# A change to a kernel

A Trainium2 kernel in raw Bass for eight cores. Each change is traced through the code before it is run; then its result is given, and at the end why.

## The inputs

From the reference program:

~~~python
kernel_name = 'mk_adj_resnorm_d2_adj_r2_c2de1d'
~~~

The reference program's inputs, by name, type and shape, before any split over the cores:

~~~text
x: float32 [128, 64, 512]
adj: float32 [64, 64]
L0_gnn_W_lang: float32 [512, 512]
L0_gnn_W_grav: float32 [512, 512]
L0_gnn_W_V: float32 [512, 512]
L0_gnn_W_O: float32 [512, 512]
L0_gnn_gate_logit: float32 []
L0_gnn_log_sigma: float32 []
L1_gnn_bias: float32 [512]
~~~

## The kernel

This version passes the check below. Parts that the changes do not touch are left out, as marked.

~~~python
from contextlib import ExitStack
import concourse.bass as bass
from concourse import mybir
CORES = 8
GRAPHS, NODES, DIM = 128, 64, 512
PART = 128
TOKENS = GRAPHS * NODES // CORES
BLOCK = 512
NB = TOKENS // BLOCK
TPB = BLOCK // PART
TILES = TOKENS // PART
DC = DIM // PART
# ... lines 13 to 18 left out
LANG, GRAV = 0, 1
Z_FILLS = 2 * DC
M_FILL = NB * Z_FILLS
Y_FILL = M_FILL + DC
# ... lines 23 to 31 left out
def build(nc, x, xT, w_langT, w_gravT, w_v, w_oT, small, bias, out):
# ... lines 33 to 36 left out
    with ExitStack() as ctx:
        def sb(name, shape, dt=fp32):
            return ctx.enter_context(nc.sbuf_tensor(name, shape, dt))
        def sem(name):
            return ctx.enter_context(nc.semaphore(name))
        stage = [sb(f"stage{n}", [PART, DC, DIM]) for n in range(4)]
        lang_raw, hT_raw0, grav_raw, hT_raw1 = stage
        v_raw, o_raw = lang_raw, hT_raw0
        x_in = [grav_raw, hT_raw1]
        o_blk = [v_raw, o_raw]
        def split_pair(name):
            return sb(f"{name}_hi", [PART, DC, DIM], fp32r), sb(f"{name}_lo", [PART, DC, DIM], fp32r)
        lang_hi, lang_lo = split_pair("lang")
        grav_hi, grav_lo = split_pair("grav")
        v_hi, v_lo = split_pair("v")
        o_hi, o_lo = split_pair("o")
        hT_split = [split_pair(f"hT{b}") for b in range(NB)]
        hT_hi, hT_lo = [p[0] for p in hT_split], [p[1] for p in hT_split]
        M_hi, M_lo = lang_hi, lang_lo
        zT = sb("zT", [PART, DC, 2, 2, BLOCK], fp32r)
        y_hi = [zT[:, t // 2, t % 2, 0, :] for t in range(TILES)]
        y_lo = [zT[:, t // 2, t % 2, 1, :] for t in range(TILES)]
        h1_hi = [(v_hi, v_lo)[t // TPB][:, t % TPB, :] for t in range(TILES)]
# ... lines 60 to 63 left out
        S = [sb(f"S{w}", [PART, TPB, NODES]) for w in range(2)]
# ... lines 65 to 79 left out
        adj2 = sb("adj2", [PART, NODES])
        mask = sb("mask", [PART, NODES])
        bias_b = sb("bias_b", [PART, DIM])
        gain = sb("gain", [PART, 2])
        wtmp = sb("wtmp", [PART, 4])
        neg_c = sb("neg_c", [PART, 1])
        scale = [sb(f"scale{w}", [PART, TPB]) for w in range(2)]
        sq_max = sb("sq_max", [PART, TPB])
        deg = [sb(f"deg{w}", [PART, TPB]) for w in range(2)]
        minus_half = sb("minus_half", [PART, TPB])
        st = [sb(f"st{n}", [PART, TILES, 6]) for n in range(2)]
        mv = [sb(f"mv{n}", [PART, TILES, 2]) for n in range(2)]
        var_e = [sb(f"var_e{n}", [PART, TILES]) for n in range(2)]
        neg_m = [sb(f"neg_m{n}", [PART, TILES]) for n in range(2)]
        rstd = [sb(f"rstd{n}", [PART, TILES]) for n in range(2)]
        shift = sb("shift", [PART, TILES])
        ring = [ctx.enter_context(nc.psum_tensor(f"ring{b}", [PART, BLOCK], fp32)) for b in range(4)]
        gram = [ctx.enter_context(nc.psum_tensor(f"gram{w}", [PART, TPB, 2, PART], fp32)) for w in range(2)]
        gram_bank = [gram[w][:, 2 * p:2 * p + 2, :, :].rearrange("p t l n -> p (t l n)")
                     for w in range(2) for p in range(2)]
# ... lines 100 to 114 stand in the diff
        v_loaded = [sem(f"v_loaded{c}") for c in range(DC)]
        o_loaded = [sem(f"o_loaded{c}") for c in range(DC)]
        small_loaded = sem("small_loaded")
        bias_loaded = sem("bias_loaded")
        x_loaded = [sem(f"x_loaded{b}") for b in range(NB)]
        out_stored = sem("out_stored")
        lang_hi_ready = sem("lang_hi_ready")
        split_hi = sem("split_hi")
        split_lo = sem("split_lo")
        split_lo_pool = sem("split_lo_pool")
        exps_ready = sem("exps_ready")
        dve_setup = sem("dve_setup")
        pool_setup = sem("pool_setup")
        filled = sem("filled")
        taken_hi = sem("taken_hi")
        taken_lo = sem("taken_lo")
        gram_filled = sem("gram_filled")
        lang_step = sem("lang_step")
        grav_step = sem("grav_step")
        k_step = sem("k_step")
# ... lines 135 to 158 left out
        LANG_HT0, GRAV_SPLIT = 2 * DC + 1, 3 * DC
        HI_GRAV, HI_HT1 = 2 * DC, 3 * DC
        HT0_HI = (1, 3, 4, 5)
        GRAV_HI = (2, 6, 7, 8)
        HT0_LO = (2, 5, 7, 9)
        GRAV_LO = (3, 10, 11, 12)
        NEG_C_DONE, SCALARS_DONE = 2, 4
        POOL_CONSTANTS, MASK_DONE, W1_DONE = 3, 6, 8
        def z_number(b, w, j):
            return b * Z_FILLS + w * DC + j
        def gram_number(b, w):
            return 2 * b + w
        def lang_at(b, name):
            return len(LANG_STEPS) * b + LANG_STEPS.index(name) + 1
        def grav_at(b, name):
            return len(GRAV_STEPS) * b + GRAV_STEPS.index(name) + 1
        def k_at(b, name):
            return len(K_STEPS) * b + K_STEPS.index(name) + 1
        def low_square(q, m):
            dst = KT[q * SQUARE:(q + 1) * SQUARE, :, m * SQUARE:(m + 1) * SQUARE]
            src = K_turned[m * SQUARE:(m + 1) * SQUARE, :, q % 2 * SQUARE:(q % 2 + 1) * SQUARE]
            return dst, src
        def scale_square(w, q, m):
            dst = scale_cols[w][q * SQUARE:(q + 1) * SQUARE, :, m % 2 * SQUARE:(m % 2 + 1) * SQUARE]
            return dst, scale_turned[w][m * SQUARE:(m + 1) * SQUARE, :, :]
        block = ctx.enter_context(nc.Block())
        @block.sync
        def _(sp):
            def load_first(c):
                sp.dma_start(lang_raw[:, c, :], w_langT[c * PART:(c + 1) * PART, :]).then_inc(lang_loaded[c], 16)
# ... lines 189 to 195 stand in the diff
            load_first(3)
            load_grav(1)
            load_grav(2)
            load_grav(3)
            sp.dma_start(small_in[:, :], small).then_inc(small_loaded, 16)
            for c in range(DC):
                sp.dma_start(hT_raw1[:, c, :], xT[1, c]).then_inc(hT1_loaded[c], 16)
            sp.wait_ge(split_lo, LANG_HT0)
            for c in range(DC):
                sp.dma_start(v_raw[:, c, :], w_v[c * PART:(c + 1) * PART, :]).then_inc(v_loaded[c], 16)
                sp.dma_start(o_raw[:, c, :], w_oT[c * PART:(c + 1) * PART, :]).then_inc(o_loaded[c], 16)
            sp.wait_ge(split_lo, GRAV_SPLIT)
            sp.dma_start(x_in[0][:, :, :], x_blk[0]).then_inc(x_loaded[0], 16)
            sp.dma_start(bias_b[:, :], bias.to_broadcast([PART, DIM])).then_inc(bias_loaded, 16)
            sp.wait_ge(split_lo_pool, DC)
            sp.dma_start(x_in[1][:, :, :], x_blk[1]).then_inc(x_loaded[1], 16)
            for t in range(TILES):
                if t in STORED_BY_ACT:
                    continue
                if t in OUT_ON_DVE:
                    sp.wait_ge(out_ready_dve, OUT_ON_DVE.index(t) + 1)
                else:
                    sp.wait_ge(out_ready, OUT_ON_ACT.index(t) + 1)
                sp.dma_start(out_tile[t], o[t]).then_inc(out_stored, 16)
            sp.wait_ge(out_stored, 16 * TILES)
        @block.tensor
        def _(pe):
            def three_pass(dst, terms, done):
                last = None
                for n, (a_hi, a_lo, b_hi, b_lo) in enumerate(terms):
                    pe.matmul(dst, a_hi, b_hi, start=n == 0, stop=False)
                    pe.matmul(dst, a_hi, b_lo, start=False, stop=False)
                    last = pe.matmul(dst, a_lo, b_hi, start=False, stop=n == len(terms) - 1)
                last.then_inc(done, 1)
# ... lines 230 to 239 stand in the diff
                    if b == 1 and w == 0 and j == 0:
                        pe.wait_ge(split_lo_pool, k + 1)
                    pe.matmul(fill_bank(n), w_hi[:, k, sl], hT_hi[b][:, k, :], start=k == 0, stop=False)
                    pe.matmul(fill_bank(n), w_hi[:, k, sl], hT_lo[b][:, k, :], start=False, stop=False)
# ... lines 244 to 250 stand in the diff
                if b > 0 and w == GRAV:
                    pe.wait_ge(grav_step, grav_at(b - 1, "WHOLE"))
                for k in range(DC):
                    pe.wait_ge(taken_lo, z_number(b, w, k) + 1)
                    for t in range(TPB):
                        sl = slice(t * PART, (t + 1) * PART)
                        last = pe.matmul(gram[w][:, t, :, :], zT[:, k, w, 0, sl], zT[:, k, w, :, sl],
                                         start=k == 0 and t % 2 == 0, stop=k == DC - 1, skip_group_check=True)
                last.then_inc(gram_filled, 1)
            def m_fill(i):
                n = M_FILL + i
                pe.wait_ge(taken_lo, n - DC + 1)
                if i == 0:
                    pe.wait_ge(split_lo_pool, 3 * DC)
                sl = slice(i * PART, (i + 1) * PART)
                three_pass(fill_bank(n), [(v_hi[:, k, sl], v_lo[:, k, sl], o_hi[:, k, :], o_lo[:, k, :])
                                          for k in range(DC)], filled)
            def y_fill(t):
                n = Y_FILL + t
                if t >= 2:
                    pe.wait_ge(taken_lo, n - 1)
                b, sl = t // TPB, slice(t % TPB * PART, (t % TPB + 1) * PART)
                for c in range(DC):
                    if t == 0:
                        pe.wait_ge(taken_lo, M_FILL + max(c + 1, 2))
                    pe.matmul(fill_bank(n), hT_hi[b][:, c, sl], M_hi[:, c, :], start=c == 0, stop=False)
                    pe.matmul(fill_bank(n), hT_hi[b][:, c, sl], M_lo[:, c, :], start=False, stop=False)
                    last = pe.matmul(fill_bank(n), hT_lo[b][:, c, sl], M_hi[:, c, :], start=False, stop=c == DC - 1)
                last.then_inc(filled, 1)
            def attend(t):
# ... lines 281 to 288 left out
                    return
                pe.wait_ge(kt_lo_ready, b + 1)
                pe.wait_ge(taken_lo, Y_FILL + t + 1)
                pe.matmul(dst, KT_hi[b][:, c, :], y_hi[t], start=False, stop=False, skip_group_check=True)
                pe.matmul(dst, KT_hi[b][:, c, :], y_lo[t], start=False, stop=False, skip_group_check=True)
                pe.matmul(dst, KT_lo[b][:, c, :], y_hi[t], start=False, stop=True, skip_group_check=True)\
                    .then_inc(attend_filled, 1)
            def mix(t):
                dst = mix_bank[t]
                pe.wait_ge(bias_seeded, t + 1)
                if t in WHOLE_TILES:
                    pe.wait_ge(w1_hi_ready, t + 1)
                    pe.wait_ge(h1_hi_ready, t + 1)
                    pe.matmul(dst, W1_whole[:, WHOLE_TILES.index(t), :], o[t], start=False, stop=True,
                              skip_group_check=True).then_inc(mix_filled, 1)
                    return
                pe.wait_ge(w1_lo_ready, t + 1)
                pe.wait_ge(h1_lo_ready, t + 1)
                pe.matmul(dst, W1_hi[:, t, :], h1_hi[t], start=False, stop=False, skip_group_check=True)
                pe.matmul(dst, W1_lo[:, t, :], h1_hi[t], start=False, stop=False, skip_group_check=True)
# ... lines 309 to 342 stand in the diff
            z_fill(1, LANG, 1)
            z_fill(1, LANG, 2)
            z_fill(1, LANG, 3)
            z_fill(1, GRAV, 0)
            gram_fill(1, LANG)
            z_fill(1, GRAV, 1)
            z_fill(1, GRAV, 2)
            z_fill(1, GRAV, 3)
            m_fill(0)
            gram_fill(1, GRAV)
            m_fill(1)
            m_fill(2)
            m_fill(3)
            y_fill(0)
            y_fill(1)
            attend(0)
            y_fill(2)
            attend(1)
            y_fill(3)
            attend(2)
# ... lines 363 to 380 left out
        def _(act):
            def split(raw, hi, c, loaded):
                act.wait_ge(loaded, 16)
                act.activation(hi[:, c, :], raw[:, c, :], ACT.Copy).then_inc(split_hi, 1)
            def take(n, dst):
                act.wait_ge(filled, n + 1)
                act.activation(dst, fill_bank(n), ACT.Copy).then_inc(taken_hi, 1)
            def take_z(b, w, j):
                if b > 0 and j == 0:
                    act.wait_ge(gram_filled, gram_number(b - 1, w) + 1)
                take(z_number(b, w, j), zT[:, j, w, 0, :])
            def take_m(i):
                take(M_FILL + i, M_hi[:, i, :])
            def take_y(t):
                if t == 0:
                    act.wait_ge(gram_filled, 2 * NB)
                take(Y_FILL + t, o[t] if t in WHOLE_TILES else y_hi[t])
            def scale_squares(b, w):
                if w == LANG:
                    act.wait_ge(lang_step, lang_at(b, "TURNED"))
                else:
                    act.wait_ge(grav_step, grav_at(b, "TURNED"))
                for q in range(QUADRANTS):
                    dst, src = scale_square(w, q, q)
                    act.activation(dst, src, ACT.Copy).then_inc(scale_own[w], 1)
# ... lines 406 to 421 left out
            def seed_x(t):
                if t % TPB == 0:
                    act.wait_ge(x_loaded[t // TPB], 16)
                if t < 2:
                    act.wait_ge(taken_lo, M_FILL + DC - 2 + t + 1)
                else:
                    act.wait_ge(h1_lo_ready, t - 1)
                act.activation(attend_bank[t % 2], x_tile[t], ACT.Copy).then_inc(x_seeded, 1)
            def seed_bias(t):
                if t == 0:
                    act.wait_ge(bias_loaded, 16)
                    act.wait_ge(lang_step, lang_at(1, "WHOLE"))
                elif t == 2:
                    act.wait_ge(grav_step, grav_at(1, "WHOLE"))
                elif t in (4, 5) and t + 2 not in WHOLE_TILES:
                    act.wait_ge(taken_lo, Y_FILL + t + 3)
                elif t in (4, 5):
                    act.wait_ge(taken_hi, Y_FILL + t + 3)
                elif t >= 6:
                    act.wait_ge(out_ready, OUT_ON_ACT.index(t - 6) + 1)
                act.activation(mix_bank[t], bias_b[:, :], ACT.Copy).then_inc(bias_seeded, 1)
            def h1_high(t):
                dst = o[t] if t in WHOLE_TILES else h1_hi[t]
                act.wait_ge(negated[0], t + 1)
                act.activation(dst, attend_bank[t % 2], ACT.Identity, bias=neg_m[0][:, t:t + 1])\
                    .then_inc(h1_hi_ready, 1)
# ... lines 448 to 452 left out
                act.activation(dst, W1[:, :], ACT.Copy, scale=rstd[0][:, t:t + 1]).then_inc(w1_hi_ready, 1)
            def out_tile_norm(t):
                act.wait_ge(shifted, t + 1)
                act.activation(o[t], mix_bank[t], ACT.Identity, bias=shift[:, t:t + 1],
                               scale=rstd[1][:, t:t + 1]).then_inc(out_ready, 1)
            def store_tile(t):
                act.wait_ge(out_ready, OUT_ON_ACT.index(t) + 1)
                act.dma_start(out_tile[t], o[t]).then_inc(out_stored, 16)
            def gate_exponentials():
                act.wait_ge(small_loaded, 16)
                act.activation(wtmp[:, 0:1], gate_in, ACT.Exp, scale=-1.0).then_inc(exps_ready, 1)
                act.activation(wtmp[:, 1:2], sigma_in, ACT.Exp, scale=-2.0).then_inc(exps_ready, 1)
            split(hT_raw0, hT_hi[0], 0, hT0_loaded[0])
            split(grav_raw, grav_hi, 0, grav_loaded[0])
            split(hT_raw0, hT_hi[0], 1, hT0_loaded[1])
            split(hT_raw0, hT_hi[0], 2, hT0_loaded[2])
            split(hT_raw0, hT_hi[0], 3, hT0_loaded[3])
            split(grav_raw, grav_hi, 1, grav_loaded[1])
            split(grav_raw, grav_hi, 2, grav_loaded[2])
            gate_exponentials()
# ... lines 473 to 508 stand in the diff
            seed_bias(1)
            take_m(1)
            take_m(2)
            seed_bias(2)
            seed_bias(3)
# ... lines 514 to 522 stand in the diff
            w1_high(0)
            take_y(2)
            seed_x(2)
            h1_high(1)
            take_y(3)
# ... lines 528 to 535 stand in the diff
            h1_high(3)
            take_y(5)
# ... lines 538 to 547 stand in the diff
            out_tile_norm(1)
            seed_x(7)
            take_y(7)
            seed_bias(5)
            seed_bias(6)
            h1_high(6)
            w1_high(6)
            seed_bias(7)
            h1_high(7)
            w1_high(7)
            out_tile_norm(2)
            out_tile_norm(3)
            out_tile_norm(4)
            out_tile_norm(5)
            out_tile_norm(6)
            store_tile(6)
        @block.vector
        def _(dve):
# ... lines 566 to 573 stand in the diff
                dve.wait_ge(split_hi, n)
                dve.tensor_tensor(lo[:, c, :], raw[:, c, :], hi[:, c, :].bitcast(fp32), ALU.subtract)\
                    .then_inc(split_lo, 1)
            def take(n, hi, lo):
                dve.wait_ge(taken_hi, n + 1)
                dve.tensor_tensor(lo, fill_bank(n), hi.bitcast(fp32), ALU.subtract).then_inc(taken_lo, 1)
            def take_z(b, w, j):
                take(z_number(b, w, j), zT[:, j, w, 0, :], zT[:, j, w, 1, :])
            def take_m(i):
                take(M_FILL + i, M_hi[:, i, :], M_lo[:, i, :])
            def take_y(t):
                take(Y_FILL + t, y_hi[t], y_lo[t])
            def gate_and_width():
                dve.wait_ge(exps_ready, 2)
                dve.tensor_scalar(wtmp[:, 2:3], wtmp[:, 0:1], 1.0, None, ALU.add).then_inc(dve_setup, 1)
                dve.tensor_scalar(neg_c[:, :], wtmp[:, 1:2], -0.5, None, ALU.mult).then_inc(dve_setup, 1)
                dve.wait_ge(dve_setup, 1)
                dve.reciprocal(gain[:, 0:1], wtmp[:, 2:3]).then_inc(dve_setup, 1)
                dve.wait_ge(dve_setup, 3)
# ... lines 593 to 599 left out
            def turn_gram(b, w):
                dve.wait_ge(gram_filled, gram_number(b, w) + 1)
                for g in range(2):
                    rows = slice(g * NODES, (g + 1) * NODES)
                    dve.transpose(turned[w][rows, :, :], gram[w][rows, :, 1, rows]).then_inc(step[w], 1)
            def sum_gram(b, w):
                dve.wait_ge(step[w], at[w](b, "TURN_B"))
                for q in range(QUADRANTS):
                    g, rows = q // 2, slice(q * SQUARE, (q + 1) * SQUARE)
                    for c in range(2):
                        mirror = slice((2 * g + c) * SQUARE, (2 * g + c + 1) * SQUARE)
                        cols, turned_cols = slice(c * SQUARE, (c + 1) * SQUARE), slice(
# ... lines 612 to 614 left out
            def whole_gram(b, w):
                dve.wait_ge(step[w], at[w](b, "SUM"))
                for g in range(2):
                    rows = slice(g * NODES, (g + 1) * NODES)
                    dve.tensor_tensor(S[w][rows, :, :], gram[w][rows, :, 1, rows], S[w][rows, :, :], ALU.add)\
                        .then_inc(step[w], 1)
            def diagonal(b, w):
                if b == 0:
                    dve.wait_ge(small_loaded, 16)
                dve.wait_ge(step[w], at[w](b, "WHOLE"))
                dve.tensor_tensor(D[w][:, :, :], S[w][:, :, :], eye_b, ALU.mult).then_inc(step[w], 1)
            def squares(b, w):
                dve.wait_ge(step[w], at[w](b, "DIAG"))
                dve.reduce_sum(scale[w][:, :], D[w][:, :, :], AX.X).then_inc(step[w], 1)
# ... lines 629 to 631 left out
            def column_factors(b, w):
                dve.wait_ge(step[w], at[w](b, "TURNED"))
                for q in range(QUADRANTS):
                    dst, src = scale_square(w, q, q ^ 1)
                    dve.tensor_copy(dst, src).then_inc(scale_off[w], 1)
# ... lines 637 to 639 left out
            def lang_squares_max(b):
                dve.wait_ge(lang_step, lang_at(b, "SQ"))
                dve.tensor_scalar(sq_max[:, :], scale[LANG][:, :], EPS * EPS, None, ALU.max).then_inc(lang_step, 1)
            def lang_positive(b):
                if b == 0:
                    dve.wait_ge(pool_setup, MASK_DONE)
                dve.wait_ge(lang_step, lang_at(b, "DIAG"))
                dve.scalar_tensor_tensor(S[LANG][:, :, :], S[LANG][:, :, :], 0.0, mask_t, ALU.max, ALU.mult)\
                    .then_inc(lang_step, 1)
            def lang_turn_norms(b):
                dve.wait_ge(rnorm_ready, b + 1)
                turn_scale(b, LANG)
# ... lines 652 to 663 left out
            def grav_rows(b):
                dve.scalar_tensor_tensor(S[GRAV][:, :, :], S[GRAV][:, :, :], -2.0, over_cols(scale[GRAV]),
                                         ALU.mult, ALU.add).then_inc(grav_step, 1)
# ... lines 667 to 689 left out
            def scale_kernel(b, w):
                dve.wait_ge(step[w], at[w](b, "FACTOR"))
                dve.tensor_tensor(S[w][:, :, :], S[w][:, :, :], over_cols(deg[w]), ALU.mult).then_inc(step[w], 1)
# ... lines 693 to 696 left out
            def turn_weights(b):
                dve.wait_ge(k_step, k_at(b, "K_SUM"))
                if b > 0:
                    dve.wait_ge(kt_diag, QUADRANTS * b)
                dve.transpose(K_turned[:, :, :], K[:, :, :]).then_inc(k_step, 1)
# ... lines 702 to 708 left out
            def kt_low(b):
                dve.wait_ge(kt_hi_ready, b + 1)
                dve.tensor_tensor(KT_lo[b][:, :, :], KT[:, :, :], KT_hi[b][:, :, :].bitcast(fp32), ALU.subtract)\
                    .then_inc(kt_lo_ready, 1)
            def residual_sums(t):
                dve.wait_ge(attend_filled, t + 1)
                dve.bn_stats(st[0][:, t, :], attend_bank[t % 2]).then_inc(sums[0], 1)
# ... lines 716 to 718 left out
            def mean_variance(n, t):
                dve.wait_ge(sums[n], t + 1)
                dve.bn_aggr(mv[n][:, t, :], st[n][:, t, :]).then_inc(moments[n], 1)
            def negate_mean(n, t):
                dve.wait_ge(moments[n], t + 1)
                dve.tensor_scalar(neg_m[n][:, t:t + 1], mv[n][:, t, 0:1], -1.0, None, ALU.mult)\
                    .then_inc(negated[n], 1)
            def guard_variance(n, t):
                dve.wait_ge(moments[n], t + 1)
                dve.tensor_scalar(var_e[n][:, t:t + 1], mv[n][:, t, 1:2], LN_EPS, None, ALU.add)\
                    .then_inc(guarded[n], 1)
            def h1_low(t):
                dve.wait_ge(h1_hi_ready, t + 1)
                dve.scalar_tensor_tensor(h1_lo[t], attend_bank[t % 2], neg_m[0][:, t:t + 1], h1_hi[t].bitcast(fp32),
                                         ALU.add, ALU.subtract).then_inc(h1_lo_ready, 1)
            def w1_low(t):
                dve.wait_ge(w1_hi_ready, t + 1)
                dve.scalar_tensor_tensor(W1_lo[:, t, :], W1[:, :], rstd[0][:, t:t + 1], W1_hi[:, t, :].bitcast(fp32),
                                         ALU.mult, ALU.subtract).then_inc(w1_lo_ready, 1)
            def out_tile_norm(t):
# ... lines 739 to 747 stand in the diff
            split(hT_raw0, hT_hi[0], hT_lo[0], 1, HT0_HI[1])
            lang_high(2)
            lang_low(2)
            split(hT_raw0, hT_hi[0], hT_lo[0], 2, HT0_HI[2])
            lang_high(3)
            lang_low(3)
            split(hT_raw0, hT_hi[0], hT_lo[0], 3, HT0_HI[3])
            split(grav_raw, grav_hi, grav_lo, 1, GRAV_HI[1])
            split(grav_raw, grav_hi, grav_lo, 2, GRAV_HI[2])
            gate_and_width()
            split(grav_raw, grav_hi, grav_lo, 3, GRAV_HI[3])
            take_z(0, LANG, 0)
            take_z(0, LANG, 1)
            take_z(0, LANG, 2)
# ... lines 762 to 795 stand in the diff
            degrees_max(0, GRAV)
            degrees_inverse(0, LANG)
            degrees_inverse(0, GRAV)
            row_factors(0, LANG)
            row_factors(0, GRAV)
            scale_kernel(0, LANG)
# ... lines 802 to 853 stand in the diff
            residual_sums(1)
# ... lines 855 to 876 stand in the diff
            mean_variance(1, 0)
            mix_sums(1)
            h1_low(3)
            take_y(5)
            w1_low(3)
            residual_sums(4)
            mean_variance(0, 4)
            negate_mean(0, 4)
            guard_variance(0, 4)
            guard_variance(1, 0)
# ... lines 887 to 892 stand in the diff
            mean_variance(0, 5)
# ... lines 894 to 900 stand in the diff
            h1_low(5)
            w1_low(5)
            mean_variance(1, 3)
            negate_mean(1, 2)
            guard_variance(1, 3)
            negate_mean(1, 3)
            residual_sums(6)
            mean_variance(0, 6)
            guard_variance(0, 6)
            negate_mean(0, 6)
            mix_sums(4)
            residual_sums(7)
            mean_variance(0, 7)
            guard_variance(0, 7)
# ... lines 915 to 922 stand in the diff
            mean_variance(1, 6)
            negate_mean(1, 5)
            guard_variance(1, 6)
            negate_mean(1, 6)
            mix_sums(7)
            mean_variance(1, 7)
            guard_variance(1, 7)
            out_tile_norm(7)
        @block.gpsimd
        def _(pool):
            def split(raw, hi, lo, c, n):
                pool.wait_ge(split_hi, n + 1)
                pool.tensor_tensor(lo[:, c, :], raw[:, c, :], hi[:, c, :].bitcast(fp32), ALU.subtract)\
                    .then_inc(split_lo_pool, 1)
            def masks_and_mix_weights():
                pool.wait_ge(pool_setup, POOL_CONSTANTS)
                pool.wait_ge(small_loaded, 16)
                pool.tensor_tensor(mask[:, :], adj_in, eye, ALU.mult).then_inc(pool_setup, 1)
                pool.tensor_tensor(adj2[:, :], adj_in, adj_in, ALU.mult).then_inc(pool_setup, 1)
                pool.wait_ge(pool_setup, POOL_CONSTANTS + 2)
                pool.tensor_tensor(mask[:, :], adj_in, mask[:, :], ALU.subtract).then_inc(pool_setup, 1)
                for g in range(2):
                    rows = slice(g * NODES, (g + 1) * NODES)
# ... lines 946 to 951 left out
            def inverse_deviation(n, t):
                sl = slice(t, t + 1)
                pool.wait_ge(guarded[n], t + 1)
                pool.tensor_tensor(rstd[n][:, sl], var_e[n][:, sl], minus_half[:, 0:1], ALU.pow)\
                    .then_inc(ln_step[n], 1)
            def out_shift(t):
                sl = slice(t, t + 1)
                pool.wait_ge(negated[1], t + 1)
                pool.wait_ge(ln_step[1], t + 1)
                pool.tensor_tensor(shift[:, sl], neg_m[1][:, sl], rstd[1][:, sl], ALU.mult).then_inc(shifted, 1)
# ... lines 962 to 965 left out
            split(hT_raw1, hT_hi[1], hT_lo[1], 0, HI_GRAV + 0)
            split(hT_raw1, hT_hi[1], hT_lo[1], 1, HI_GRAV + 1)
            split(hT_raw1, hT_hi[1], hT_lo[1], 2, HI_GRAV + 2)
            split(hT_raw1, hT_hi[1], hT_lo[1], 3, HI_GRAV + 3)
            split(v_raw, v_hi, v_lo, 0, HI_HT1 + 0)
            split(o_raw, o_hi, o_lo, 0, HI_HT1 + 1)
            split(v_raw, v_hi, v_lo, 1, HI_HT1 + 2)
            split(o_raw, o_hi, o_lo, 1, HI_HT1 + 3)
            split(v_raw, v_hi, v_lo, 2, HI_HT1 + 4)
            split(o_raw, o_hi, o_lo, 2, HI_HT1 + 5)
            split(v_raw, v_hi, v_lo, 3, HI_HT1 + 6)
            split(o_raw, o_hi, o_lo, 3, HI_HT1 + 7)
            inverse_norms(0)
            inverse_norms(1)
            inverse_deviation(0, 0)
            inverse_deviation(0, 1)
            inverse_deviation(0, 2)
            inverse_deviation(0, 3)
            inverse_deviation(0, 4)
# ... lines 985 to 992 stand in the diff
            out_shift(3)
# ... lines 994 to 1001 stand in the diff
            inverse_deviation(1, 7)
def kernel(x, adj, L0_gnn_W_lang, L0_gnn_W_grav, L0_gnn_W_V, L0_gnn_W_O, L0_gnn_gate_logit,
           L0_gnn_log_sigma, L1_gnn_bias):
    import numpy as np
    import concourse.bacc as bacc
    from concourse.bass_utils import run_bass_kernel_spmd
    x = np.ascontiguousarray(x).reshape(CORES, TOKENS, DIM)
    xT = np.ascontiguousarray(x.reshape(CORES, NB, BLOCK, DC, PART).transpose(0, 1, 3, 4, 2))
    two = PART // NODES
    scalars = [np.full((PART, 1), np.asarray(v).reshape(()), dtype=np.float32)
               for v in (L0_gnn_gate_logit, L0_gnn_log_sigma)]
    shared = {
        "w_langT": np.ascontiguousarray(np.asarray(L0_gnn_W_lang).T),
        "w_gravT": np.ascontiguousarray(np.asarray(L0_gnn_W_grav).T),
        "w_v": np.ascontiguousarray(L0_gnn_W_V),
        "w_oT": np.ascontiguousarray(np.asarray(L0_gnn_W_O).T),
        "small": np.concatenate([np.tile(np.eye(NODES, dtype=np.float32), (two, 1)), np.tile(np.asarray(adj), (two, 1)),
                                 *scalars], axis=1),
        "bias": np.ascontiguousarray(L1_gnn_bias).reshape(1, DIM),
    }
    arrays = [{"x": x[c], "xT": xT[c], **shared} for c in range(CORES)]
# ... lines 1023 to 1025 left out
    aps["out"] = nc.dram_tensor("out", (TOKENS, DIM), mybir.dt.float32, kind="ExternalOutput").ap()
    build(nc, **aps)
    res = run_bass_kernel_spmd(nc, arrays, core_ids=list(range(CORES)))
    return np.concatenate([res.results[c]["out"] for c in range(CORES)]).reshape(GRAPHS, NODES, DIM)
~~~

## The check

Each version is built for the chip and then run in the instruction-level simulator with its race detector on. The run must end, and the outputs must be finite and agree with the reference within bounds. A version can fail by a data race, a semaphore race, a deadlock, NaN or inf, wrong values, a read of memory that it has not written, or a refusal by the build. The simulator fills memory that was never written with NaN and refuses most reads of bytes that still belong to an earlier tile.

## Change 1, to the kernel above

~~~diff
--- before.py
+++ after.py
@@ -100,15 +100,16 @@
         mix_bank = gram_bank + [ring[0][:, :], ring[1][:, :]] + gram_bank[:2]
         attend_bank = [ring[2][:, :], ring[3][:, :]]
         def fill_bank(n):
-            if n in (DC, DC + 1):
-                return gram_bank[2 + n - DC]
+            if DC <= n < Z_FILLS:
+                return gram_bank[n - DC]
             if n >= Y_FILL:
                 return ring[(n - Y_FILL) % 2][:, :]
             return ring[n % 4][:, :]
         def bank_before(n):
-            earlier = [m for m in range(n) if m not in (DC, DC + 1) and m % 4 == n % 4]
+            earlier = [m for m in range(n) if not DC <= m < Z_FILLS and m % 4 == n % 4]
             return earlier[-1]
-        lang_loaded = [sem(f"lang_loaded{c}") for c in range(DC)]
+        lang_loaded_half = [sem(f"lang_loaded_half{h}") for h in range(2)]
+        lang_loaded = [None] + [sem(f"lang_loaded{c}") for c in range(1, DC)]
         hT0_loaded = [sem(f"hT0_loaded{c}") for c in range(DC)]
         grav_loaded = [sem(f"grav_loaded{c}") for c in range(DC)]
         hT1_loaded = [sem(f"hT1_loaded{c}") for c in range(DC)]
@@ -189,7 +190,11 @@
                 sp.dma_start(hT_raw0[:, c, :], xT[0, c]).then_inc(hT0_loaded[c], 16)
             def load_grav(c):
                 sp.dma_start(grav_raw[:, c, :], w_gravT[c * PART:(c + 1) * PART, :]).then_inc(grav_loaded[c], 16)
-            load_first(0)
+            half = DIM // 2
+            sp.dma_start(hT_raw0[:, 0, :], xT[0, 0]).then_inc(hT0_loaded[0], 16)
+            for h in range(2):
+                sp.dma_start(lang_raw[:, 0, h * half:(h + 1) * half], w_langT[0:PART, h * half:(h + 1) * half])\
+                    .then_inc(lang_loaded_half[h], 16)
             load_grav(0)
             load_first(1)
             load_first(2)
@@ -230,10 +235,10 @@
             def z_fill(b, w, j):
                 n = z_number(b, w, j)
                 w_hi, w_lo = ((lang_hi, lang_lo), (grav_hi, grav_lo))[w]
-                if n not in (DC, DC + 1):
+                if b > 0:
                     pe.wait_ge(taken_lo, bank_before(n) + 1)
                 sl = slice(j * PART, (j + 1) * PART)
-                begun = n in (DC, DC + 1)
+                begun = b == 0
                 for k in range(1 if begun else 0, DC):
                     if b == 0 and j == 0:
                         pe.wait_ge(split_lo, GRAV_LO[k])
@@ -244,7 +249,7 @@
                     last = pe.matmul(fill_bank(n), w_lo[:, k, sl], hT_hi[b][:, k, :], start=False, stop=k == DC - 1)
                 last.then_inc(filled, 1)
             def gram_fill(b, w):
-                if b == 0 and w == GRAV:
+                if b == 0 and w == LANG:
                     pe.wait_ge(taken_lo, DC + 2)
                 if b > 0 and w == LANG:
                     pe.wait_ge(lang_step, lang_at(b - 1, "WHOLE"))
@@ -309,34 +314,45 @@
                 pe.matmul(dst, W1_hi[:, t, :], h1_lo[t], start=False, stop=True, skip_group_check=True)\
                     .then_inc(mix_filled, 1)
             def first_z():
-                for k in range(DC):
-                    pe.wait_ge(lang_hi_ready, k + 1)
+                def column(j):
+                    return slice(j * PART, (j + 1) * PART)
+                pe.wait_ge(split_hi, HT0_HI[0])
+                for h in range(2):
+                    pe.wait_ge(lang_hi_ready, h + 1)
+                    for j in (2 * h, 2 * h + 1):
+                        pe.matmul(fill_bank(j), lang_hi[:, 0, column(j)], hT_hi[0][:, 0, :], start=True, stop=False)
+                    pe.wait_ge(split_lo, 1)
+                    for j in (2 * h, 2 * h + 1):
+                        pe.matmul(fill_bank(j), lang_hi[:, 0, column(j)], hT_lo[0][:, 0, :], start=False, stop=False)
+                pe.wait_ge(split_lo, 2)
+                for j in range(DC):
+                    pe.matmul(fill_bank(j), lang_lo[:, 0, column(j)], hT_hi[0][:, 0, :], start=False, stop=False)
+                pe.wait_ge(split_lo, GRAV_LO[0])
+                for j in range(DC):
+                    bank = fill_bank(z_number(0, GRAV, j))
+                    pe.matmul(bank, grav_hi[:, 0, column(j)], hT_hi[0][:, 0, :], start=True, stop=False)
+                    pe.matmul(bank, grav_hi[:, 0, column(j)], hT_lo[0][:, 0, :], start=False, stop=False)
+                    pe.matmul(bank, grav_lo[:, 0, column(j)], hT_hi[0][:, 0, :], start=False, stop=False)
+                for k in range(1, DC):
+                    pe.wait_ge(lang_hi_ready, k + 2)
                     pe.wait_ge(split_hi, HT0_HI[k])
                     for j in range(DC):
-                        sl = slice(j * PART, (j + 1) * PART)
-                        pe.matmul(fill_bank(j), lang_hi[:, k, sl], hT_hi[0][:, k, :], start=k == 0, stop=False)
+                        pe.matmul(fill_bank(j), lang_hi[:, k, column(j)], hT_hi[0][:, k, :], start=False, stop=False)
                     pe.wait_ge(split_lo, HT0_LO[k])
                     for j in range(DC):
-                        sl = slice(j * PART, (j + 1) * PART)
-                        pe.matmul(fill_bank(j), lang_hi[:, k, sl], hT_lo[0][:, k, :], start=False, stop=False)
-                        last = pe.matmul(fill_bank(j), lang_lo[:, k, sl], hT_hi[0][:, k, :], start=False, stop=k == DC - 1)
+                        pe.matmul(fill_bank(j), lang_hi[:, k, column(j)], hT_lo[0][:, k, :], start=False, stop=False)
+                        last = pe.matmul(fill_bank(j), lang_lo[:, k, column(j)], hT_hi[0][:, k, :], start=False,
+                                         stop=k == DC - 1)
                         if k == DC - 1:
                             last.then_inc(filled, 1)
-                    if k == 0:
-                        pe.wait_ge(split_lo, GRAV_LO[0])
-                        for j in range(2):
-                            bank, sl = fill_bank(z_number(0, GRAV, j)), slice(j * PART, (j + 1) * PART)
-                            pe.matmul(bank, grav_hi[:, 0, sl], hT_hi[0][:, 0, :], start=True, stop=False)
-                            pe.matmul(bank, grav_hi[:, 0, sl], hT_lo[0][:, 0, :], start=False, stop=False)
-                            pe.matmul(bank, grav_lo[:, 0, sl], hT_hi[0][:, 0, :], start=False, stop=False)
             pe.wait_ge(pool_setup, 1)
             for n in range(WARM_UP):
                 pe.matmul(ring[0][:, 0:PART], KT[:, 0, :], KT[:, 0, :], start=True, stop=True)
             first_z()
             z_fill(0, GRAV, 0)
             z_fill(0, GRAV, 1)
+            z_fill(0, GRAV, 2)
             gram_fill(0, LANG)
-            z_fill(0, GRAV, 2)
             z_fill(0, GRAV, 3)
             z_fill(1, LANG, 0)
             gram_fill(0, GRAV)
@@ -473,36 +489,36 @@
             split(grav_raw, grav_hi, 3, grav_loaded[3])
             split(hT_raw1, hT_hi[1], 0, hT1_loaded[0])
             split(hT_raw1, hT_hi[1], 1, hT1_loaded[1])
+            split(hT_raw1, hT_hi[1], 2, hT1_loaded[2])
             take_z(0, LANG, 0)
             take_z(0, LANG, 1)
             take_z(0, LANG, 2)
             take_z(0, LANG, 3)
-            split(hT_raw1, hT_hi[1], 2, hT1_loaded[2])
             split(hT_raw1, hT_hi[1], 3, hT1_loaded[3])
+            split(v_raw, v_hi, 0, v_loaded[0])
             take_z(0, GRAV, 0)
-            split(v_raw, v_hi, 0, v_loaded[0])
             split(o_raw, o_hi, 0, o_loaded[0])
+            split(v_raw, v_hi, 1, v_loaded[1])
             take_z(0, GRAV, 1)
-            split(v_raw, v_hi, 1, v_loaded[1])
             split(o_raw, o_hi, 1, o_loaded[1])
             split(v_raw, v_hi, 2, v_loaded[2])
+            take_z(0, GRAV, 2)
             split(o_raw, o_hi, 2, o_loaded[2])
             split(v_raw, v_hi, 3, v_loaded[3])
-            take_z(0, GRAV, 2)
             split(o_raw, o_hi, 3, o_loaded[3])
             take_z(0, GRAV, 3)
             take_z(1, LANG, 0)
-            scale_squares(0, LANG)
             take_z(1, LANG, 1)
             take_z(1, LANG, 2)
+            scale_squares(0, GRAV)
             take_z(1, LANG, 3)
-            scale_squares(0, GRAV)
+            scale_squares(0, LANG)
+            take_z(1, GRAV, 0)
             exponentials(0)
-            take_z(1, GRAV, 0)
             take_z(1, GRAV, 1)
             kt_squares(0)
+            take_z(1, GRAV, 2)
             kt_high(0)
-            take_z(1, GRAV, 2)
             take_z(1, GRAV, 3)
             take_m(0)
             seed_bias(0)
@@ -514,9 +530,9 @@
             seed_x(0)
             scale_squares(1, GRAV)
             take_m(3)
+            seed_x(1)
+            take_y(0)
             scale_squares(1, LANG)
-            take_y(0)
-            seed_x(1)
             exponentials(1)
             take_y(1)
             h1_high(0)
@@ -528,8 +544,8 @@
             w1_high(1)
             seed_x(3)
             kt_squares(1)
+            h1_high(2)
             kt_high(1)
-            h1_high(2)
             take_y(4)
             w1_high(2)
             seed_x(4)
@@ -538,10 +554,10 @@
             w1_high(3)
             seed_x(5)
             h1_high(4)
+            take_y(6)
             w1_high(4)
-            take_y(6)
+            seed_bias(4)
             seed_x(6)
-            seed_bias(4)
             out_tile_norm(0)
             h1_high(5)
             w1_high(5)
@@ -566,8 +582,12 @@
             def lang_high(c):
                 dve.wait_ge(lang_loaded[c], 16)
                 dve.tensor_copy(lang_hi[:, c, :], lang_raw[:, c, :]).then_inc(lang_hi_ready, 1)
+            def lang_high_part(h):
+                part = slice(h * DIM // 2, (h + 1) * DIM // 2)
+                dve.wait_ge(lang_loaded_half[h], 16)
+                dve.tensor_copy(lang_hi[:, 0, part], lang_raw[:, 0, part]).then_inc(lang_hi_ready, 1)
             def lang_low(c):
-                dve.wait_ge(lang_hi_ready, c + 1)
+                dve.wait_ge(lang_hi_ready, c + 2)
                 dve.tensor_tensor(lang_lo[:, c, :], lang_raw[:, c, :], lang_hi[:, c, :].bitcast(fp32), ALU.subtract)\
                     .then_inc(split_lo, 1)
             def split(raw, hi, lo, c, n):
@@ -739,9 +759,10 @@
                 dve.wait_ge(ln_step[1], t + 1)
                 dve.tensor_scalar(o[t], mix_bank[t], mv[1][:, t, 0:1], rstd[1][:, t:t + 1],
                                   ALU.subtract, ALU.mult).then_inc(out_ready_dve, 1)
-            lang_high(0)
+            lang_high_part(0)
+            split(hT_raw0, hT_hi[0], hT_lo[0], 0, HT0_HI[0])
+            lang_high_part(1)
             lang_low(0)
-            split(hT_raw0, hT_hi[0], hT_lo[0], 0, HT0_HI[0])
             split(grav_raw, grav_hi, grav_lo, 0, GRAV_HI[0])
             lang_high(1)
             lang_low(1)
@@ -762,34 +783,34 @@
             take_z(0, LANG, 3)
             take_z(0, GRAV, 0)
             take_z(0, GRAV, 1)
+            take_z(0, GRAV, 2)
             turn_gram(0, LANG)
             sum_gram(0, LANG)
-            take_z(0, GRAV, 2)
+            take_z(0, GRAV, 3)
             whole_gram(0, LANG)
+            take_z(1, LANG, 0)
             diagonal(0, LANG)
-            squares(0, LANG)
-            take_z(0, GRAV, 3)
-            lang_squares_max(0)
-            lang_positive(0)
-            take_z(1, LANG, 0)
-            lang_turn_norms(0)
-            column_factors(0, LANG)
             turn_gram(0, GRAV)
             sum_gram(0, GRAV)
             take_z(1, LANG, 1)
             whole_gram(0, GRAV)
+            squares(0, LANG)
+            diagonal(0, GRAV)
             take_z(1, LANG, 2)
-            diagonal(0, GRAV)
             squares(0, GRAV)
+            lang_squares_max(0)
             grav_turn_squares(0)
             column_factors(0, GRAV)
+            grav_rows(0)
+            lang_positive(0)
             take_z(1, LANG, 3)
-            grav_rows(0)
+            lang_turn_norms(0)
             grav_distance(0)
+            column_factors(0, LANG)
             lang_rows(0)
             lang_cols(0)
+            take_z(1, GRAV, 0)
             grav_masked(0)
-            take_z(1, GRAV, 0)
             degrees(0, LANG)
             degrees(0, GRAV)
             degrees_max(0, LANG)
@@ -802,52 +823,51 @@
             scale_kernel(0, GRAV)
             sum_kernels(0)
             turn_weights(0)
+            take_z(1, GRAV, 1)
             kt_squares(0)
-            take_z(1, GRAV, 1)
             turn_gram(1, LANG)
+            take_z(1, GRAV, 2)
             kt_low(0)
-            take_z(1, GRAV, 2)
             sum_gram(1, LANG)
             take_z(1, GRAV, 3)
             whole_gram(1, LANG)
+            take_m(0)
             diagonal(1, LANG)
-            take_m(0)
-            squares(1, LANG)
             turn_gram(1, GRAV)
             sum_gram(1, GRAV)
             take_m(1)
             whole_gram(1, GRAV)
+            squares(1, LANG)
             diagonal(1, GRAV)
+            take_m(2)
+            squares(1, GRAV)
             lang_squares_max(1)
-            squares(1, GRAV)
-            take_m(2)
             grav_turn_squares(1)
             column_factors(1, GRAV)
             grav_rows(1)
             lang_positive(1)
+            take_m(3)
             lang_turn_norms(1)
             grav_distance(1)
-            take_m(3)
             column_factors(1, LANG)
+            take_y(0)
             lang_rows(1)
-            take_y(0)
             lang_cols(1)
             grav_masked(1)
             degrees(1, LANG)
             degrees(1, GRAV)
+            take_y(1)
+            residual_sums(0)
+            mean_variance(0, 0)
+            negate_mean(0, 0)
+            guard_variance(0, 0)
             degrees_max(1, LANG)
             degrees_max(1, GRAV)
             degrees_inverse(1, LANG)
             degrees_inverse(1, GRAV)
             row_factors(1, LANG)
-            take_y(1)
-            residual_sums(0)
-            mean_variance(0, 0)
-            negate_mean(0, 0)
-            guard_variance(0, 0)
             row_factors(1, GRAV)
             scale_kernel(1, LANG)
-            scale_kernel(1, GRAV)
             h1_low(0)
             take_y(2)
             w1_low(0)
@@ -855,22 +875,23 @@
             mean_variance(0, 1)
             negate_mean(0, 1)
             guard_variance(0, 1)
+            scale_kernel(1, GRAV)
             sum_kernels(1)
-            turn_weights(1)
             h1_low(1)
             take_y(3)
             w1_low(1)
             residual_sums(2)
+            turn_weights(1)
+            mean_variance(0, 2)
             kt_squares(1)
-            mean_variance(0, 2)
             negate_mean(0, 2)
             guard_variance(0, 2)
             mix_sums(0)
-            kt_low(1)
+            residual_sums(3)
             h1_low(2)
             take_y(4)
+            kt_low(1)
             w1_low(2)
-            residual_sums(3)
             mean_variance(0, 3)
             negate_mean(0, 3)
             guard_variance(0, 3)
@@ -887,6 +908,7 @@
             negate_mean(1, 0)
             mean_variance(1, 1)
             guard_variance(1, 1)
+            negate_mean(1, 1)
             mix_sums(2)
             h1_low(4)
             residual_sums(5)
@@ -894,7 +916,6 @@
             negate_mean(0, 5)
             w1_low(4)
             guard_variance(0, 5)
-            negate_mean(1, 1)
             mix_sums(3)
             mean_variance(1, 2)
             guard_variance(1, 2)
@@ -915,8 +936,8 @@
             negate_mean(0, 7)
             mix_sums(5)
             mean_variance(1, 4)
+            guard_variance(1, 4)
             mix_sums(6)
-            guard_variance(1, 4)
             mean_variance(1, 5)
             negate_mean(1, 4)
             guard_variance(1, 5)
@@ -985,8 +1006,8 @@
             inverse_deviation(1, 0)
             out_shift(0)
             inverse_deviation(1, 1)
+            out_shift(1)
             inverse_deviation(0, 5)
-            out_shift(1)
             inverse_deviation(1, 2)
             out_shift(2)
             inverse_deviation(1, 3)
@@ -994,8 +1015,8 @@
             inverse_deviation(0, 6)
             inverse_deviation(0, 7)
             inverse_deviation(1, 4)
+            out_shift(4)
             inverse_deviation(1, 5)
-            out_shift(4)
             inverse_deviation(1, 6)
             out_shift(5)
             out_shift(6)
~~~

### Trace

1. The diff, in order.
 - fill_bank/bank_before: fills n = 4..7 move to gram_bank[0..3]; previously only 4 and 5 moved, to gram_bank[2..3].
 - lang_loaded[0] becomes two half semaphores.
 - sync: hT0 chunk 0 loads first, then two half loads of lang chunk 0.
 - z_fill: the bank wait applies only for b > 0, and `begun = b == 0`.
 - gram_fill: the `DC + 2` wait moves from GRAV to LANG.
 - first_z: lang halves, and all four GRAV k = 0 terms. z_fill(0, GRAV, 2) precedes gram_fill(0, LANG).
 - ACT order: splits, take_z, scale_squares, seed_x, kt_high, seed_bias(4).
 - DVE: lang_high_part, lang_low count c + 2, new list order.
 - Pool: out_shift(1) and out_shift(4) move earlier.

2. Banks. gram_bank is built `for w in range(2) for p in range(2)`, so entries 0 and 1 are gram[0] (LANG) and entries 2 and 3 are gram[1] (GRAV). Fills 0..3 use ring[0..3]; n = 4 and 5 use the two banks of gram[0], n = 6 and 7 the two banks of gram[1]. n = 8 gives ring[0]. bank_before(8) skips 4..7 and returns 0, so z_fill(1, LANG, 0) waits for taken_lo >= 1. For ring[0] that is right, since fill 0 was its last user.

3. Halves of lang. Does any index meet lang_loaded[0] = None? lang_high now runs for c = 1..3, and lang_high_part reads lang_loaded_half[h]. Each half semaphore gets one 16. Slices for h = 0 and 1 are 0:256 and 256:512, the same columns as the DMAs. Columns j = 0, 1 lie in half 0 and j = 2, 3 in half 1, matching `lang_hi_ready >= h + 1`. Closed.

4. Counts. lang_hi_ready reaches 2 after the halves, then 3, 4, 5 for c = 1..3; lang_low(c) waits c + 2 and first_z waits k + 2. split_lo on DVE runs hT0 chunk 0 = 1, lang_low(0) = 2, grav 0 = 3, lang_low(1) = 4, hT0 chunk 1 = 5, then 6, 7, 8, 9, and grav 1 = 10. first_z uses 1 for hT_lo and 2 for lang_lo; HT0_LO[1..3] = 5, 7, 9, GRAV_LO[0] = 3 and GRAV_LO[1] = 10 all agree. The first chunk's split waits split_hi >= 1, ACT's first instruction, whose load is now issued first.

5. first_z accumulation. Each of ring[0..3] and gram_bank[0..3] gets one start=True matmul at k = 0, and z_fill for b = 0 begins at k = 1 with start=False. One group per bank, so no first_mm clears another group's bits. The GRAV k = 0 terms need grav_lo chunk 0, covered by split_lo >= 3.

6. gram_fill(0, LANG). It overwrites gram[0], which holds fills 4 and 5. Is that after both are read? It waits `pe.wait_ge(taken_lo, DC + 2)` = 6. DVE increments taken_lo in order for LANG 0..3 then GRAV 0, 1, and each DVE take waits for taken_hi of the same n, so ACT's read precedes it. Six means fills 4 and 5 are consumed. Closed by that wait.

7. gram_fill(0, GRAV). It overwrites gram[1], which holds fills 6 and 7. What must be waited for is taken_lo >= 8. With b = 0 and w = GRAV none of the three conditional waits applies. The loop then starts with k = 0: `pe.wait_ge(taken_lo, z_number(b, w, k) + 1)` = 4 + 0 + 1 = 5. After it all t run: t = 0 has start=True in gram_bank[2], the bank of fill 6, and t = 2 has start=True in gram_bank[3], the bank of fill 7. Only k = 3 waits for 8, after three rounds of writes into both banks.

8. Could an earlier wait on PE supply the 8? The PE order is gram_fill(0, LANG), z_fill(0, GRAV, 3), z_fill(1, LANG, 0), gram_fill(0, GRAV). The first gives 6. z_fill(0, GRAV, 3) has no bank wait for b = 0. z_fill(1, LANG, 0) waits for taken_lo >= 1 and for split_lo_pool up to 4. The fourth Pool split needs split_hi >= 12, which is ACT's split of hT1 chunk 3; on ACT that stands before `take_z(0, GRAV, 0)`, so it says nothing about fills 6 and 7. No route reaches 8.

9. The other side. DVE runs take_z(0, GRAV, 2), turn_gram(0, LANG), sum_gram(0, LANG), then take_z(0, GRAV, 3). ACT's take_z(0, GRAV, 3) follows several splits that depend on v and o loads. So ACT's copy and DVE's subtract read gram_bank[3] with nothing ordering them before PE's k = 0 matmul there; fill 6 has the same hole, since only 6 is known. The Trainium skill's PSUM page says two engines on one bank and quadrant at once raise PSUM_COLLISION and are not arbitrated. If PE wins, the z value is also destroyed.

10. Deadlock, briefly. ACT's seed_x(1) waits for M_FILL + 4, DVE's take_m(3); that needs ACT's take_m(3) just before, and grav_turn_squares(1), which DVE issues earlier. scale_squares(0, GRAV) waits for grav TURNED, which DVE reaches needing only takes through (1, LANG, 2), already issued on ACT. gram_fill(0, GRAV) at k = 3 waits for 8, which DVE supplies without needing that fill. No cycle appears. The lang steps keep their relative order (DIAG, SQ, max, positive, turned), so the positional counts hold; some step lists are left out.

11. The tail. seed_bias(4) waits for take_y(6), which ACT now issues before it. out_shift(1) on Pool waits negated[1] >= 2, and negate_mean(1, 1) was moved earlier on DVE. Nothing there comes ahead of step 7.

12. Weighing. The moved GRAV fills 2 and 3 occupy the gram[1] banks, while the guard went to LANG only, with no counterpart of 8 for GRAV. The missing order exists on every schedule, in the first block, before any output; a race detector should report it. Wrong values would be a consequence, met later. The forecast is a data race between PE's gram_fill(0, GRAV) and the takes of fills 6 and 7.

Verdict before the run: it fails with a data race (chance of passing: 4 in 100).

### Result

The version failed with a data race.

~~~text
PsumBankConflict: PSUM bank conflict (core 0): PE WRITE(gram1) and the earlier Activation READ(gram1) both use PSUM bank 6, partitions 0-31, and nothing orders them: the earlier instruction is Activation instruction #26 and engine PE is only synchronized with Activation instructions through #23.
Prior Instruction I-717 : ACT Activation wait:S[filled]>=7 out=[dt.float32r@zT_set+5120:[[8192, 128], [1, 512]]] in=[dt.float32@gram1_set:[[1024, 128], [1, 512]], 0, 1, 0] func=ActivationFunctionType.Copy  update:S[taken_hi]++1
Current Instruction I-264 :  PE Matmult wait:S[taken_lo]>=5 out=[dt.float32@gram1_set:[[1024, 128], [1, 256]]] in=[dt.float32r@zT_set+1024:[[8192, 128], [512, 2], [1, 128]], dt.float32r@zT_set+1024:[[8192, 128], [1, 128]]] start_tensor_calc=True stop_tensor_calc=False tile_size=(128, 128) tile_position=(0, 0) 
~~~

## Trying a fix

Step 7 found this fault: gram1 bank 6 is gram_bank[2], and PE's `taken_lo >= 5` orders it only through Activation #23, while the read of fill 6 is #26. Both gram1 banks are affected. GRAV needs a count of 8 before its first matmul; LANG keeps 6.

~~~diff
--- before.py
+++ after.py
@@ -250,6 +250,6 @@
                 last.then_inc(filled, 1)
             def gram_fill(b, w):
-                if b == 0 and w == LANG:
-                    pe.wait_ge(taken_lo, DC + 2)
+                if b == 0:
+                    pe.wait_ge(taken_lo, DC + 2 * (w + 1))
                 if b > 0 and w == LANG:
                     pe.wait_ge(lang_step, lang_at(b - 1, "WHOLE"))
~~~

With LANG = 0 and GRAV = 1 the wait is 6 or 8. Count 8 follows DVE's take of fill 7, itself after ACT's copy, so both gram1 banks are free. DVE reaches it needing only gram_fill(0, LANG) and z_fill(0, GRAV, 3), both earlier on PE, so no cycle arises. The remaining risk is a second fault in the long reordering, where left-out PE lines and step lists matter; the visible orders look sound. Chance of passing: 88 in 100.

The patched version passed the check.

The patched version passed the check; it was not run on a chip. The wait for 8 cures the fault in both gram1 banks. It gives up only the unsafe early start of GRAV's first three `k` rounds.

Two statements need correcting. Activation #23 is the take of fill 5, so `DC + 2` = 6 supplies it, not 5. "Needing only" is false: DVE's eighth take also follows `take_z(0, GRAV, 2)` and ACT's copies.

## Why change 1 failed

A PSUM bank and quadrant may be handed from one engine to another only when something orders the two accesses, here a counted wait, as the check demands and the Trainium skill's PSUM page agrees. Before the change, fills 4 and 5 lay in gram[1], and the wait for 6 in `gram_fill(0, GRAV)` covered both. On a chip, overlap raises PSUM_COLLISION, and an early PE write destroys values not yet taken.

The trace in hindsight. The forecast was right: the run failed with the data race it named. Steps 7 and 8 decided it, and both hold: the first wait is short, and no earlier PE wait supplies the rest.

Step 10 says that DVE reaches grav TURNED "needing only takes", which is too narrow: `turn_gram(0, GRAV)` also waits for `gram_filled` to reach 2, so it needs `gram_fill(0, GRAV)`. That fill waits for eight takes, which ACT and DVE issue earlier, so the printed lines show no cycle there. The no-cycle claim of step 10 rests partly on left-out step lists and gates, and the claim of step 11 partly on the left-out `WHOLE_TILES`. The pass of the patched version, whose only difference is this wait, settles both for the simulator. The message names only one pair, but step 9's hazard on `gram_bank[3]` was open in the same way.

To carry over. When a change parks more partial results in PSUM banks that a later fill overwrites, check for each such bank that the overwriting engine's wait before its first write counts the last reader of that bank, for every branch that shares the guard.
